# A change to a kernel

A Trainium2 kernel in Tile for eight cores. Each change is traced through the code before it is run; then its result is given, and at the end why.

## The inputs

From the reference program:

~~~python
kernel_name = 'mk_seq_preln_d1_jaxref_r8_125019'
_drawn_inputs = setup_float32
def setup_float32(seed: int=0):
    np.random.seed(seed)
    _w = jnp.asarray
    def _L0_attn_setup():
        import jax, jax.numpy as jnp
        import numpy as np
        B, S, HID = (1, 256, 512)
        NH, NKV = (32, 8)
        HD = HID // NH
        GROUPS = NH // NKV
        ROPE_THETA = 10000.0
        def _rope_cos_sin(seq_len, head_dim, dtype=jnp.float32):
            inv_freq = 1.0 / ROPE_THETA ** (jnp.arange(0, head_dim, 2, dtype=jnp.float32) / head_dim)
            t = jnp.arange(seq_len, dtype=jnp.float32)
            freqs = jnp.outer(t, inv_freq)
            emb = jnp.concatenate([freqs, freqs], axis=-1)
            return (jnp.cos(emb).astype(dtype), jnp.sin(emb).astype(dtype))
        def _rotate_half(x):
            x1, x2 = jnp.split(x, 2, axis=-1)
            return jnp.concatenate([-x2, x1], axis=-1)
        def _apply_rope(x, cos, sin):
            return x * cos[None, None] + _rotate_half(x) * sin[None, None]
        key = jax.random.key(0)
        k1, k2, k3, k4, k5 = jax.random.split(key, 5)
        return {'hidden_states': jax.random.normal(k1, (B, S, HID), jnp.float32), 'Wq': jax.random.normal(k2, (NH * HD, HID), jnp.float32) * 0.02, 'Wk': jax.random.normal(k3, (NKV * HD, HID), jnp.float32) * 0.02, 'Wv': jax.random.normal(k4, (NKV * HD, HID), jnp.float32) * 0.02, 'Wo': jax.random.normal(k5, (HID, NH * HD), jnp.float32) * 0.02}
    _L0_attn_in = _L0_attn_setup()
    def _L0_ffn_setup():
        import jax, jax.numpy as jnp
        import numpy as np
        HIDDEN = 512
        INTER = 1376
        key = jax.random.key(0)
        k0, k1, k2, k3 = jax.random.split(key, 4)
        scale_h = 1.0 / np.sqrt(HIDDEN)
        scale_i = 1.0 / np.sqrt(INTER)
        return {'x': jax.random.normal(k0, (4, 32, HIDDEN), dtype=jnp.float32), 'w_gate': jax.random.normal(k1, (INTER, HIDDEN), dtype=jnp.float32) * scale_h, 'w_up': jax.random.normal(k2, (INTER, HIDDEN), dtype=jnp.float32) * scale_h, 'w_down': jax.random.normal(k3, (HIDDEN, INTER), dtype=jnp.float32) * scale_i}
    _L0_ffn_in = _L0_ffn_setup()
    _d = {'L0_attn_hidden_states': _L0_attn_in['hidden_states'], 'L0_attn_Wq': _L0_attn_in['Wq'], 'L0_attn_Wk': _L0_attn_in['Wk'], 'L0_attn_Wv': _L0_attn_in['Wv'], 'L0_attn_Wo': _L0_attn_in['Wo'], 'L0_ffn_w_gate': _L0_ffn_in['w_gate'], 'L0_ffn_w_up': _L0_ffn_in['w_up'], 'L0_ffn_w_down': _L0_ffn_in['w_down']}
    _x0 = _d['L0_attn_hidden_states']
    _d['L0_attn_hidden_states'] = jax.random.normal(jax.random.fold_in(jax.random.key(0), 1), (2, 1024, 512), dtype=_x0.dtype)
    del _x0
    return _d
def setup_float32(seed=0):
    import zlib
    import numpy as np
    out = dict(_drawn_inputs(seed))
    spreads = {}
    factors = {'L0_attn_Wq': 8.0, 'L0_attn_Wk': 8.0, 'L0_attn_Wv': 2.691, 'L0_attn_Wo': 2.788}
    for name, (base, spread) in spreads.items():
        noise = np.random.default_rng([zlib.crc32(name.encode()), seed]).standard_normal(out[name].shape)
        drawn = base * np.exp(spread * noise) if base else spread * noise
        out[name] = jnp.asarray(drawn.astype(out[name].dtype))
    for name, factor in factors.items():
        out[name] = (out[name] * factor).astype(out[name].dtype)
    return out
def setup_inputs():
    return {k: jnp.asarray(v).astype(jnp.bfloat16) for k, v in setup_float32(0).items()}
~~~

## The kernel

This version passes the check below.

~~~python
from contextlib import ExitStack
import numpy as np
import ml_dtypes
from concourse import bass, mybir
from concourse.libnrt import PhysicalAddress, get_dma_mask_from_physical, logical_to_physical_core_id
F32 = mybir.dt.float32
BF = mybir.dt.bfloat16
FP = mybir.dt.float16
I32 = mybir.dt.int32
AF = mybir.ActivationFunctionType
OP = mybir.AluOpType
AX = mybir.AxisListType
NEG = -1.0e9
GUESS = 28.0
THRESH = 0.2495
GROUPS = [list(range(8))]
def input_shard_spec():
    return {"L0_attn_hidden_states": ("core_a", None, None)}
def _tables():
    inv = 1.0 / 10000.0 ** (np.arange(0, 16, 2, dtype=np.float32) / 16.0)
    t = np.arange(1024, dtype=np.float32)
    fr = np.outer(t, inv)
    cos = np.concatenate([np.cos(fr), np.cos(fr)], -1)
    sin = np.concatenate([-np.sin(fr), np.sin(fr)], -1)
    cs = np.stack([cos, sin], 1).astype(np.float16)
    kcs = np.ascontiguousarray(cs.reshape(8, 128, 2, 16).transpose(1, 2, 0, 3))
    qcs = np.ascontiguousarray(cs.reshape(2, 128, 4, 2, 16).transpose(2, 1, 3, 0, 4))
    v = np.arange(32)
    p = np.arange(128)
    L = np.zeros((4, 128, 128), np.float32)
    for i in range(4):
        m = (4 * v[:, None] + i < p[None]) & (p[None] <= 4 * v[:, None] + i + 4)
        L[i] = np.tile(np.where(m, NEG, 0.0), (4, 1))
    R = np.tile(np.where(v[:, None] >= v[None], 1.0, 0.0), (4, 1))
    tt = np.arange(128)
    kk = np.arange(512)
    M = np.stack([np.where(kk[None] <= 4 * tt[:, None] + i, 0.0, NEG) for i in range(4)])
    pos = 4 * tt[None] + np.arange(4)[:, None]
    sh = np.select([pos < 1, pos < 2, pos < 4, pos < 8, pos < 16, pos < 32], [0.0, 6.0, 11.0, 16.0, 20.0, 24.0], GUESS) / 8.0
    G = np.stack([sh, -sh], -1).astype(np.float32)
    bf = ml_dtypes.bfloat16
    return G, kcs, qcs, L.astype(bf), R.astype(bf), M.astype(bf), np.eye(128, dtype=np.float32)
def kernel(tc, ins, outs):
    nc = tc.nc
    x = ins["L0_attn_hidden_states"]
    wq, wk, wv, wo = (ins["L0_attn_W" + s] for s in "qkvo")
    wg, wu, wd = ins["L0_ffn_w_gate"], ins["L0_ffn_w_up"], ins["L0_ffn_w_down"]
    out = outs[0]
    pid = nc.partition_id()
    own = pid % 4
    G_h, kcs_h, qcs_h, L_h, R_h, M_h, eye = _tables()
    dram = lambda a, n: nc.inline_tensor(a, name=n)
    kcs_d, qcs_d = dram(kcs_h, "kcs_d"), dram(qcs_h, "qcs_d")
    G_d = dram(G_h, "G_d")
    L_d, R_d, M_d = dram(L_h, "L_d"), dram(R_h, "R_d"), dram(M_h, "M_d")
    eyef_d = dram(eye.astype(np.float16), "eyef_d")
    eyeb_d = dram(eye.astype(ml_dtypes.bfloat16), "eyeb_d")
    with ExitStack() as es:
        sb = es.enter_context(tc.sbuf_pool(name="sb", bufs=1))
        wk_ = es.enter_context(tc.sbuf_pool(name="wk", bufs=2))
        pp = es.enter_context(tc.sbuf_pool(name="pp", bufs=6))
        sps = es.enter_context(tc.psum_pool(name="sps", bufs=3))
        spo = es.enter_context(tc.psum_pool(name="spo", bufs=1))
        spm = es.enter_context(tc.psum_pool(name="spm", bufs=1))
        def wide(dt=F32):
            return sps.tile([128, 2, 512 if dt == F32 else 1024], dt, name="S", tag="S")
        def bank(shape, dt=F32, big=False):
            if big:
                return sps.tile(shape, dt, name="S", tag="S")
            return spm.tile(shape, dt, name="mp", tag="misc")
        xT = sb.tile([128, 4, 1024], BF, name="xT")
        wkvT = sb.tile([128, 4, 256], BF, name="wkvT")
        wqT = sb.tile([128, 4, 512], BF, name="wqT")
        woT = sb.tile([128, 4, 512], BF, name="woT")
        wgT = sb.tile([128, 4, 1376], BF, name="wgT")
        wuT = sb.tile([128, 4, 1376], BF, name="wuT")
        wdT = sb.tile([128, 11, 512], BF, name="wdT")
        xo = sb.tile([128, 2, 512], BF, name="xo")
        kcs = sb.tile([128, 2, 8, 16], FP, name="kcs")
        qcs = sb.tile([128, 2, 2, 16], FP, name="qcs")
        Lm = sb.tile([128, 128], BF, name="Lm")
        Rm = sb.tile([128, 32], BF, name="Rm")
        Mk = sb.tile([128, 512], BF, name="Mk")
        idf = sb.tile([128, 128], FP, name="idf")
        idb = sb.tile([128, 128], BF, name="idb")
        onesb = sb.tile([128, 128], BF, name="onesb")
        Gs = sb.tile([128, 2, 2], F32, name="Gs")
        mhalf = sb.tile([128, 4], F32, name="mhalf")
        x0 = x[0]
        xor = x0.rearrange("(c t four) h -> t c (four h)", c=2, four=4)[:, :, bass.ds(own * 512, 512)]
        tiny = sb.tile([128, 1], F32, name="tiny")
        nc.vector.memset(mhalf[:], -0.5)
        nc.vector.memset(tiny[:], 1.0e-37)
        nc.vector.memset(Gs[:, 1, 0:1], GUESS / 8.0)
        nc.vector.memset(Gs[:, 1, 1:2], -GUESS / 8.0)
        hot = sb.tile([128, 512], BF, name="hot")
        junk = sb.tile([128, 4], F32, name="junk")
        nc.vector.memset(onesb[:], 1.0 / 512.0)
        nc.vector.memset(hot[:], 0.0)
        nc.sync.dma_start_transpose(wkvT[:, :, 0:128], wk[:, :])
        nc.sync.dma_start_transpose(xT[:, :, 0:512], x0[0:512, :])
        nc.sync.dma_start_transpose(wqT[:], wq[:, :])
        nc.sync.dma_start_transpose(wkvT[:, :, 128:256], wv[:, :])
        nc.sync.dma_start_transpose(xT[:, :, 512:1024], x0[512:1024, :])
        nc.sync.dma_start(Mk[:], M_d.rearrange("i t k -> t i k")[:, bass.ds(own, 1), :])
        nc.sync.dma_start(Lm[:], L_d.rearrange("i t k -> t i k")[:, bass.ds(own, 1), :])
        nc.sync.dma_start(Rm[:], R_d[:])
        nc.sync.dma_start(idb[:], eyeb_d[:])
        nc.sync.dma_start_transpose(woT[:], wo[:, :])
        nc.sync.dma_start_transpose(wgT[:], wg[:, :])
        nc.sync.dma_start_transpose(wuT[:], wu[:, :])
        nc.sync.dma_start_transpose(wdT[:, 0:10, :], wd[:, 0:1280])
        nc.sync.dma_start_transpose(wdT[:, 10:11, :], wd[:, 1248:1376])
        nc.scalar.dma_start(xo[:, 0:1, :], xor[:, 0:1, :])
        nc.gpsimd.dma_start(idf[:], eyef_d[:])
        nc.gpsimd.dma_start(qcs[:], qcs_d.rearrange("i t a c d -> t i (a c d)")[:, bass.ds(own, 1), :])
        nc.gpsimd.dma_start(kcs[:], kcs_d[:])
        nc.gpsimd.dma_start(xo[:, 1:2, :], xor[:, 1:2, :])
        nc.gpsimd.dma_start(Gs[:, 0:1, :], G_d.rearrange("i t k -> t i k")[:, bass.ds(own, 1), :])
        KT = [sb.tile([128, 2, 512], FP, name=f"KT{b}") for b in range(2)]
        V = [sb.tile([128, 4, 8, 32], BF, name=f"V{b}") for b in range(2)]
        ktok = [sb.tile([128, 4, 8, 32], FP, name=f"ktok{b}") for b in range(2)]
        qtok = [sb.tile([128, 32, 32], FP, name=f"qtok{c}") for c in range(2)]
        qsel = [sb.tile([128, 2, 4, 32], FP, name=f"qsel{c}") for c in range(2)]
        for b in range(2):
            nc.vector.memset(qtok[b][:, :, 16:32], 0.0)
            nc.vector.memset(qsel[b][:, :, :, 16:32], 0.0)
            nc.vector.memset(ktok[b][:, :, :, 17:32], 0.0)
            nc.vector.memset(ktok[b][:, :, :, 16:17], 32.0)
            nc.vector.memset(V[b][:, :, :, 17:32], 0.0)
            nc.vector.memset(V[b][:, :, :, 16:17], 1.0)
        class Stats:
            def __init__(self, n, name):
                self.n = n
                self.st = sb.tile([128, n, 6], F32, name=name + "_st")
                self.mv = sb.tile([128, n, 2], F32, name=name + "_mv")
                self.rs = sb.tile([128, n], F32, name=name + "_rs")
            def bn(self, k, src):
                nc.vector.bn_stats(self.st[:, k, :], src)
            def rstd(self):
                for k in range(self.n):
                    nc.vector.bn_aggr(self.mv[:, k, :], self.st[:, k, :])
                nc.vector.tensor_scalar(self.rs[:], self.mv[:, :, 1], 1e-5, None, OP.add)
                nc.gpsimd.tensor_tensor(self.rs[:], self.rs[:], mhalf[:, 0:self.n], OP.pow)
                return self
        wC = sb.tile([128, 4, 256], FP, name="wkvC")
        def centred(a, eng):
            cs = slice(128 * a, 128 * a + 128)
            mp = wide()
            for c in range(4):
                nc.tensor.matmul(mp[:, 0, 0:128], onesb[:], wkvT[:, c, cs], start=c == 0, stop=c == 3)
            yield
            mean = mp[:, 0, 0:128]
            if eng is nc.gpsimd:
                wm = sb.tile([128, 128], F32, name="wm")
                nc.scalar.copy(wm[:], mean)
                mean = wm[:]
                yield
            eng.tensor_tensor(wC[:, :, cs], wkvT[:, :, cs], mean.unsqueeze(1).to_broadcast([128, 4, 128]), OP.subtract)
        def k_project(b, mp):
            for k in range(4):
                kt = 4 * b + k
                for c in range(4):
                    nc.tensor.matmul(mp[:, k, :], xT[:, c, kt * 128:(kt + 1) * 128], wC[:, c, 0:128], start=c == 0 and k == 0, stop=c == 3, skip_group_check=True)
        kraws = [sb.tile([128, 4, 8, 16], FP, name=f"kraw{b}") for b in range(2)]
        def kv_rope(b, eng):
            kraw = kraws[b]
            t1 = sb.tile([128, 4, 8, 16], FP, name=f"kt1{b}")
            t2 = sb.tile([128, 4, 8, 16], FP, name=f"kt2{b}")
            cos, sin = (kcs[:, a, 4 * b:4 * b + 4, :].unsqueeze(2) for a in range(2))
            eng.tensor_tensor(t1[:], kraw[:], cos.to_broadcast([128, 4, 8, 16]), OP.mult)
            yield
            for d, s in ((slice(0, 8), slice(8, 16)), (slice(8, 16), slice(0, 8))):
                eng.tensor_tensor(t2[:, :, :, d], kraw[:, :, :, s], sin[:, :, :, d].to_broadcast([128, 4, 8, 8]), OP.mult)
                yield
            eng.tensor_tensor(t1[:], t1[:], t2[:], OP.add)
            yield
            for k in range(4):
                eng.tensor_scalar(ktok[b][:, k, :, 0:16], t1[:, k], krs[b][:, k:k + 1], None, OP.mult)
        def k_transpose(b, tp):
            for h in range(2):
                for k in range(4):
                    nc.tensor.transpose(tp[:, h, k, :], ktok[b][:, k, 4 * h:4 * h + 4, :], idf[:])
        sq = [sb.tile([128, 4, 512], BF, name=f"xsq{b}") for b in range(2)]
        krs = [sb.tile([128, 4], F32, name=f"krs{b}") for b in range(2)]
        def square(b, c, eng):
            src = xT[:, c, 512 * b:512 * b + 512]
            if eng is nc.scalar:
                nc.scalar.activation(sq[b][:, c], src, AF.Square)
            else:
                eng.tensor_tensor(sq[b][:, c], src, src, OP.mult)
        def sums(b, a, st):
            for k in range(4):
                for c in range(4):
                    src = sq[b][:, c, k * 128:(k + 1) * 128] if a else xT[:, c, 512 * b + k * 128:512 * b + (k + 1) * 128]
                    nc.tensor.matmul(st[:, b, a, k:k + 1], src, onesb[:, 0:1], start=b == 0 and a == 0 and k == 0 and c == 0, stop=c == 3, skip_group_check=True)
        def krstd(b, st):
            m, rs = sb.tile([128, 4], F32, name=f"km{b}"), krs[b]
            nc.vector.tensor_copy(m[:], st[:, b, 0, :])
            yield
            nc.vector.tensor_tensor(m[:], m[:], m[:], OP.mult)
            yield
            nc.vector.scalar_tensor_tensor(rs[:], st[:, b, 1, :], 1e-5, m[:], OP.add, OP.subtract)
            nc.gpsimd.tensor_tensor(rs[:], rs[:], mhalf[:], OP.pow)
        def v_project(b, mp):
            for k in range(4):
                for c in range(4):
                    nc.tensor.matmul(mp[:, k, :], xT[:, c, 512 * b + k * 128:512 * b + 128 + k * 128], wC[:, c, 128:256], start=c == 0 and k == 0, stop=c == 3, skip_group_check=True)
        def v_out(b, mp):
            for k in range(4):
                nc.scalar.activation(V[b][:, k, :, 0:16], mp[:, k, :].rearrange("p (g d) -> p g d", d=16), AF.Identity, scale=krs[b][:, k:k + 1])
        wq5 = wqT[:].rearrange("p k (h g j d) -> p k h j g d", h=2, g=4, j=4)
        def transpose4(src, dt, idt, name, eng=None):
            tp = bank([128, 4, 128], dt)
            for k in range(4):
                nc.tensor.transpose(tp[:, k, :], src[:, k * 128:(k + 1) * 128], idt[:])
            t = wk_.tile([128, 4, 128], dt, name=name)
            (eng or nc.vector.tensor_copy)(t[:], tp[:])
            yield
            return t
        def q_norm(c, st):
            xn = wk_.tile([128, 512], FP, name="xn")
            nc.vector.tensor_scalar(xn[:], xo[:, c, :], st.mv[:, 0, 0:1], st.rs[:, 0:1], OP.subtract, OP.mult)
            return xn
        def q_project(c, xnT):
            mp = bank([128, 32, 16], F32, True)
            for h in range(2):
                for k in range(4):
                    nc.tensor.matmul(mp[:, 16 * h:16 * h + 16, :].rearrange("p (j g) d -> p j g d", g=4), xnT[:, k, :], wq5[:, k, h],
                                     start=k == 0 and h == 0, stop=k == 3, skip_group_check=True)
            return mp
        def q_out(c, mp, both=True):
            qraw = wk_.tile([128, 32, 16], FP, name="qraw")
            sq = wk_.tile([128, 32, 16], F32, name="sq")
            nc.scalar.copy(qraw[:], mp[:])
            if both:
                nc.scalar.activation(sq[:], mp[:], AF.Square)
            return qraw, sq
        def q_rope(c, qraw):
            q = qtok[c]
            t1 = wk_.tile([128, 32, 16], FP, name="qo1")
            t2 = wk_.tile([128, 32, 16], FP, name="qo2")
            nc.gpsimd.tensor_tensor(t1[:], qraw[:], qcs[:, 0, c, :].unsqueeze(1).to_broadcast([128, 32, 16]), OP.mult)
            yield
            for d, s in ((slice(0, 8), slice(8, 16)), (slice(8, 16), slice(0, 8))):
                nc.vector.tensor_tensor(t2[:, :, d], qraw[:, :, s], qcs[:, 1, c, d].unsqueeze(1).to_broadcast([128, 32, 8]), OP.mult)
            yield
            nc.vector.tensor_tensor(q[:, :, 0:16], t1[:], t2[:], OP.add)
        def q_back(c, sq):
            q, big = qtok[c], c == 0
            n2 = wk_.tile([128, 32], F32, name="n2")
            top = wk_.tile([128, 1], F32, name="top")
            sel = wk_.tile([128, 32], F32, name="sel")
            qs = wk_.tile([128, 2, 4, 64], FP, name="qs")
            nc.vector.tensor_reduce(n2[:], sq[:], AX.X, OP.add)
            nc.vector.tensor_reduce(top[:], n2[:], AX.X, OP.max)
            yield
            nc.vector.scalar_tensor_tensor(qs[:].rearrange("p h j (g d) -> p (h j g) d", d=16), n2[:].unsqueeze(2).to_broadcast([128, 32, 16]), top[:],
                                           q[:, :, 0:16], OP.is_ge, OP.mult)
            nc.vector.tensor_tensor(qs[:, :, 0:2], qs[:, :, 0:2], qs[:, :, 2:4], OP.add)
            nc.vector.tensor_tensor(qsel[c][:, :, :, 0:16], qs[:, :, 0].rearrange("p h (g d) -> p h g d", d=16),
                                    qs[:, :, 1].rearrange("p h (g d) -> p h g d", d=16), OP.add)
            nc.vector.tensor_scalar(sel[:], n2[:], top[:], None, OP.is_ge)
            yield
            tp = bank([128, 2, 128], FP)
            for h in range(2):
                nc.tensor.transpose(tp[:, h, :], qsel[c][:, h], idf[:])
            pass
            qsT = wk_.tile([128, 2, 128], FP, name="qsT")
            nc.vector.tensor_copy(qsT[:], tp[:])
            yield
            mx = wk_.tile([128, 2], F32, name="smx")
            for kb in range(c + 1):
                if kb:
                    yield
                S = spo.tile([128, 512], F32, name="O") if kb else bank([128, 512], F32)
                for h in range(2):
                    nc.tensor.matmul(S[:], qsT[:, h, :], KT[kb][:, h, :], start=h == 0, stop=h == 1)
                if kb == c:
                    tr = wk_.tile([128, 512], BF, name="trash")
                    nc.vector.tensor_tensor_reduce(tr[:], S[:], Mk[:], 1.0, NEG * 4, OP.add, OP.max, mx[:, kb:kb + 1])
                else:
                    nc.vector.tensor_reduce(mx[:, kb:kb + 1], S[:], AX.X, OP.max)
            if c == 1:
                nc.vector.tensor_tensor(mx[:, 0:1], mx[:, 0:1], mx[:, 1:2], OP.max)
            nc.vector.tensor_scalar(mx[:, 0:1], mx[:, 0:1], -1.0 / 32.0, Gs[:, c, 0:1], OP.mult, OP.add)
            nc.vector.tensor_scalar(q[:, :, 16], sel[:], mx[:, 0:1], Gs[:, c, 1:2], OP.mult, OP.add)
            yield
            yield from q_transpose(c, False)
        def q_transpose(c, big):
            q = qtok[c]
            QT = wk_.tile([128, 2, 4, 128], FP, name="QT")
            for h in range(2):
                tp = bank([128, 4, 128], FP, big)
                for j in range(4):
                    nc.tensor.transpose(tp[:, j, :], q[:, 16 * h + 4 * j:16 * h + 4 * j + 4, :], idf[:])
                nc.vector.tensor_copy(QT[:, h], tp[:])
                if h == 0:
                    yield QT
            return QT
        lmin = sb.tile([128, 4], F32, name="lmin")
        lmax = sb.tile([128, 4], F32, name="lmax")
        def flag(rl):
            ok = sb.tile([128, 2, 4], F32, name="flo")
            mn = sb.tile([128, 1], BF, name="flm")
            bad = sb.tile([1, 1], I32, name="flb")
            nc.vector.tensor_reduce(lmin[:, 3:4], rl[:].rearrange("p j g -> p (j g)"), AX.X, OP.min)
            nc.vector.tensor_reduce(lmax[:, 3:4], rl[:].rearrange("p j g -> p (j g)"), AX.X, OP.max)
            yield
            nc.vector.tensor_scalar(ok[:, 0], lmin[:], 1.0e-30, None, OP.is_ge)
            nc.vector.tensor_scalar(ok[:, 1], lmax[:], 1.0e26, None, OP.is_le)
            nc.vector.tensor_reduce(mn[:], ok[:].rearrange("p a k -> p (a k)"), AX.X, OP.min)
            yield
            mp = bank([1, 1], F32, True)
            nc.tensor.matmul(mp[:], mn[:], onesb[:, 0:1], start=True, stop=True)
            yield
            nc.vector.tensor_scalar(bad[:], mp[:], THRESH, None, OP.is_lt)
            yield
            return nc.values_load(bad[0:1, 0:1], min_val=0, max_val=1)
        def true_max(c):
            q = qtok[c]
            nc.vector.memset(q[:, :, 16:17], 0.0)
            QT = run(q_transpose(c, True))
            ml = sb.tile([128, c + 1, 32], F32, name=f"ml{c}")
            for hd in range(32):
                h, j, gg = hd // 16, hd // 4 % 4, hd % 4
                r = slice(32 * gg, 32 * gg + 32)
                for kb in range(c + 1):
                    S = bank([128, 512], F32, True)
                    nc.tensor.matmul(S[:], QT[r, h, j, :], KT[kb][r, h, :], start=True, stop=True, tile_position=(32 * gg, 0), skip_group_check=True)
                    tr = wk_.tile([128, 512], BF, name="trash")
                    if kb == c:
                        nc.vector.tensor_tensor_reduce(tr[:], S[:], Mk[:], 1.0, NEG * 4, OP.add, OP.max, ml[:, kb, hd:hd + 1])
                    else:
                        nc.vector.tensor_reduce(ml[:, kb, hd:hd + 1], S[:], AX.X, OP.max)
            if c == 1:
                nc.vector.tensor_tensor(ml[:, 0, :], ml[:, 0, :], ml[:, 1, :], OP.max)
            nc.vector.tensor_scalar(q[:, :, 16], ml[:, 0, :], -1.0 / 32.0, None, OP.mult)
            return run(q_transpose(c, True))
        class Attention:
            def __init__(self, c, QT, checked=True):
                self.c, self.QT, self.checked = c, QT, checked
                self.A = wk_.tile([128, 32, 16], FP, name="A")
                self.P = {}
                self.ready = 0
                d = 4 * c
                self.rounds = [(h, kts) for h in range(2) for kts in [(k,) for k in range(d + 1)] + [(d + 1, d + 3), (d + 2,)]]
            def W(self, kt):
                return 128 - max(0, 32 * (kt - 4 * self.c))
            def parts(self, kts):
                o = 0
                for kt in kts:
                    W = self.W(kt)
                    yield kt, W, slice(o, o + 4 * W)
                    o += 4 * W
            def scores(self, h, kts, warm=0):
                QT = self.QT
                S2 = [wide() for _ in range(2)]
                for _ in range(warm):
                    nc.tensor.matmul(S2[0][:, 0, :], onesb[:], hot[:], start=True, stop=True, skip_group_check=True)
                diag = kts[0] >= 4 * self.c
                for m in range(2 if diag else 1):
                    for kt, W, cols in self.parts(kts):
                        for gg in range(4):
                            r = slice(32 * gg, 32 * gg + 32)
                            Sv = S2[gg // 2][:, gg % 2, cols].rearrange("p (j w) -> p j w", w=W)
                            if m == 0:
                                nc.tensor.matmul(Sv, KT[kt // 4][r, h, (kt % 4) * 128:(kt % 4 + 1) * 128], QT[r, h, :, 128 - W:128],
                                                 start=kt == kts[0], stop=not diag, tile_position=(32 * gg, 0), skip_group_check=True)
                            else:
                                nc.tensor.matmul(Sv[:, :, 0:32], Lm[r, :], Rm[r, :].unsqueeze(1).to_broadcast([32, 4, 32]),
                                                 start=False, stop=True, tile_position=(32 * gg, 0), skip_group_check=True)
                n = cols.stop
                P = pp.tile([128, 4, 512], BF, name="P")
                self.P[h, kts] = P
                for gp in range(2):
                    nc.scalar.activation(P[:, 2 * gp:2 * gp + 2, 0:n], S2[gp][:, :, 0:n], AF.Exp, scale=0.25)
            def values(self, h, kts):
                if kts[0] == 0:
                    self.O = spo.tile([128, 4, 128], F32, name="O")
                P = self.P.pop((h, kts))
                last = (h, kts) in (self.rounds[-1], self.rounds[len(self.rounds) // 2 - 1])
                for kt, W, cols in self.parts(kts):
                    for gg in range(4):
                        nc.tensor.matmul(self.O[32 * gg:32 * gg + 32, :, 128 - W:128], V[kt // 4][:, kt % 4, 4 * h + gg, :],
                                         P[:, gg, cols].rearrange("p (j w) -> p j w", w=W),
                                         start=kt == 0, stop=last, tile_position=(0, 32 * gg), skip_group_check=True)
                if last:
                    self.Os = wk_.tile([128, 4, 128], BF, name="Os")
                    if self.c == 1 and h == 1:
                        nc.scalar.activation(self.Os[:], self.O[:], AF.Identity, bias=tiny[:])
                    else:
                        nc.vector.tensor_scalar(self.Os[:], self.O[:], 1.0e-37, None, OP.add)
                    return self.normalise(h, self.Os, self.checked)
            def normalise(self, h, Os, checked=True):
                tp = bank([128, 4, 4, 32], BF)
                for j in range(4):
                    nc.tensor.transpose(tp[:, j, :, :], Os[:, j, :], idb[:])
                pass
                rl = wk_.tile([128, 4, 4], F32, name="rli")
                nc.vector.reciprocal(rl[:], tp[:, :, :, 16])
                nc.vector.tensor_tensor(self.A[:, 16 * h:16 * h + 16, :].rearrange("p (g j) d -> p j g d", j=4),
                                        tp[:, :, :, 0:16], rl[:].unsqueeze(3).to_broadcast([128, 4, 4, 16]), OP.mult)
                k = 2 * self.c + h
                if checked and k == 3:
                    self.rl = rl
                elif checked:
                    nc.vector.tensor_reduce(lmin[:, k:k + 1], rl[:].rearrange("p j g -> p (j g)"), AX.X, OP.min)
                    nc.vector.tensor_reduce(lmax[:, k:k + 1], rl[:].rearrange("p j g -> p (j g)"), AX.X, OP.max)
                self.ready += 1
                if False:
                    yield
        down_next = [False]
        ys = [Stats(1, f"sy{c}") for c in range(2)]
        def rest(c, A, yo, tail):
            y = sb.tile([128, 512], F32, name=f"y{c}")
            yn = sb.tile([128, 512], FP, name=f"yn{c}")
            yield from rest_a(c, A, y, yn, tail)
            yield
            if not tail:
                yield
            yield from rest_b(c, y, yn, yo, tail)
        def rest_a(c, A, y, yn, tail):
            AT = yield from transpose4(A[:].rearrange("p h d -> p (h d)"), FP, idf, "AT")
            mp = bank([128, 512], F32, tail)
            if tail:
                nc.tensor.matmul(mp[:], idb[:], xo[:, c, :], start=True, stop=False)
            for k in range(4):
                nc.tensor.matmul(mp[:], AT[:, k, :], woT[:, k, :], start=k == 0 and not tail, stop=k == 3)
            st = ys[c]
            if tail:
                yield
                st.bn(0, mp[:])
                nc.scalar.copy(y[:], mp[:])
                st.rstd()
                yield
            else:
                nc.vector.tensor_tensor(y[:], mp[:], xo[:, c, :], OP.add)
                st.bn(0, y[:])
            if not tail:
                st.rstd()
            mv, rs = st.mv, st.rs
            nc.vector.tensor_scalar(yn[:], y[:], mv[:, 0, 0:1], rs[:, 0:1], OP.subtract, OP.mult)
            yield
        def rest_b(c, y, yn, yo, tail):
            busy[0] = True
            ynT = yield from transpose4(yn, FP, idf, "ynT", None)
            hT = wk_.tile([128, 11, 128], BF, name="hT")
            if not tail:
                nc.vector.memset(wdT[0:32, 10, :], 0.0)
            def gate_up(t0, n):
                busy[0] = True
                if tail:
                    gp = wide()[:].rearrange("p a (m t) -> p a m t", t=128)
                    if t0 < 8:
                        up = spo.tile([128, 4, 128], F32, name="O") if t0 == 0 else bank([128, 4, 128], F32)
                        gp, up = gp[:, 0, 0:n], up[:, 0:n]
                    else:
                        gp, up = (gp[:, i, 0:n] for i in range(2))
                else:
                    S = bank([128, 4, 128])
                    gp, up = S[:, 0:n], S[:, 2:2 + n]
                for w, ps in ((wgT, gp), (wuT, up)):
                    for m in range(n):
                        s = 1248 if t0 + m == 10 else (t0 + m) * 128
                        for k in range(4):
                            nc.tensor.matmul(ps[:, m, :], w[:, k, s:s + 128], ynT[:, k, :],
                                             start=k == 0 and m == 0 and (tail or w is wgT), stop=k == 3, skip_group_check=True)
                return n, gp, up
            def act(t0, n, gp, up):
                th = sb.tile([128, n, 128], BF, name=f"th{c}{t0}{tail}")
                nc.scalar.activation(th[:], gp, AF.Tanh, scale=0.5 if tail else 1.0)
                yield
                a = sb.tile([128, n, 128], BF, name=f"sgb{c}{t0}{tail}")
                nc.vector.scalar_tensor_tensor(a[:], th[:], 1.0, gp, OP.add, OP.mult)
                yield
                if tail:
                    nc.vector.scalar_tensor_tensor(hT[:, t0:t0 + n, :], up, 0.5, a[:], OP.mult, OP.mult)
                else:
                    nc.vector.tensor_tensor(hT[:, t0:t0 + n, :], a[:], up, OP.mult)
            if tail:
                parts = [(t0, gate_up(t0, n)) for t0, n in ((0, 4), (4, 4), (8, 2), (10, 1))]
                for t0, p in parts:
                    run(act(t0, *p))
                mps = [bank([128, 256], F32), spo.tile([128, 256], F32, name="O")]
                for h, ms in ((0, range(11)), (1, range(11))):
                    if True:
                        for m in ms:
                            nc.tensor.matmul(mps[h][:], hT[:, m, :], wdT[:, m, 256 * h:256 * h + 256], start=m == 0, stop=m == 10)
                for h in range(2):
                    hs = slice(256 * h, 256 * h + 256)
                    nc.vector.tensor_tensor(yo[c][:, hs], mps[h][:], y[:, hs], OP.add)
                yield
                return
            else:
                gu = sb.tile([128, 2, 11, 128], BF, name=f"gu{c}")
                acts = lambda a, b: act(a, b - a, gu[:, 0, a:b], gu[:, 1, a:b])
                for t0, n in ((0, 1), (1, 2), (3, 2), (5, 2), (7, 2), (9, 2)):
                    _, gp, up = gate_up(t0, n)
                    nc.vector.tensor_scalar(gu[:, 0, t0:t0 + n], gp, 0.5, None, OP.mult)
                    nc.vector.tensor_copy(gu[:, 1, t0:t0 + n], up)
                    if t0 == 5:
                        run(acts(0, 5))
                    yield
                down_next[0] = True
                yield
            mp = bank([128, 512], F32, True)
            def down(*ms):
                for m in ms:
                    nc.tensor.matmul(mp[:], hT[:, m, :], wdT[:, m, :], start=m == 0, stop=m == 10)
            down(0, 1, 2)
            yield
            a1, a2 = acts(5, 8), acts(8, 11)
            next(a1)
            next(a2)
            down(3, 4)
            yield
            next(a1)
            yield
            run(a1)
            run(a2)
            down(*range(5, 11))
            yield
            nc.vector.tensor_tensor(yo[c], mp[:], y[:], OP.add)
        rc = [sb.tile([128, 8, 512], BF, name=f"rc{c}") for c in range(2)]
        yo = [r[:, 0, :] for r in rc]
        def send(cc, parts):
            for arm in tc.SwitchCoreId([mybir.EngineType.Pool, mybir.EngineType.SP], n=128):
                base = arm.logical - arm.logical % 8
                me = arm.logical % 8
                phys = [logical_to_physical_core_id(base + r, 0, trn_type="TRN2") for r in range(8)]
                masks = [get_dma_mask_from_physical(phys[r], phys[0]) for r in range(8)]
                pa = PhysicalAddress.from_phys(phys[0])
                if not me:
                    cc.wait_entry_barrier(synchronizes=[r[:, 1:8] for r in rc])
                for k, (c, hs) in enumerate(parts):
                    if me:
                        cc.remote_dma(rc[c][:, me, hs], rc[c][:, 0, hs], remote_sem=cc.sems[k], pid=pa.pnc, routing_id=pa.rid, dma_engine_mask=masks[me])
                    else:
                        cc.wait_inc(cc.sems[k], sum(bin(masks[r]).count("1") for r in range(1, 8)), acquire=[rc[c][:, 1:8, hs]])
                        dv = out.rearrange("b (c t i) h -> c t b i h", c=2, i=4)[c]
                        for b in range(2):
                            nc.sync.dma_start(out=dv[:, b, :, hs], in_=rc[c][:, 4 * b:4 * b + 4, hs])
        def run(g):
            while True:
                try:
                    next(g)
                except StopIteration as e:
                    return e.value
        class Filler:
            def __init__(self):
                self.q, self.out, self.urgent, self.held = [], {}, [], None
            def add(self, key, g):
                self.q.append((key, g))
            def step(self):
                if not self.q and not self.urgent:
                    return False
                if self.urgent and not self.held:
                    self.q.insert(0, (None, self.urgent.pop(0)))
                key, g = self.q[0]
                try:
                    self.held = next(g)
                except StopIteration as e:
                    self.out[key] = e.value
                    self.q.pop(0)
                    self.held = None
                return True
            def drain(self):
                while self.step():
                    pass
        ENG = {mybir.EngineType.PE, mybir.EngineType.Activation, mybir.EngineType.DVE, mybir.EngineType.Pool}
        def heat(n, big=False):
            warm = spo.tile([128, 512], F32, name="O") if big is False else bank([128, 512], F32, big is True)
            for _ in range(n):
                nc.tensor.matmul(warm[:], onesb[:], hot[:], start=True, stop=True, skip_group_check=True)
        sx0, sx1 = Stats(1, "sx0"), Stats(1, "sx1")
        def v_block1():
            mp = bank([128, 4, 128])
            v_project(1, mp)
            busy[0] = True
            rb = krs[1][:].unsqueeze(2).unsqueeze(3).to_broadcast([128, 4, 8, 16])
            nc.vector.tensor_tensor(V[1][:, :, :, 0:16], mp[:].rearrange("p k (g d) -> p k g d", d=16), rb, OP.mult)
        def side1(qb):
            heat(3, None)
            yield
            tp = spo.tile([128, 2, 4, 128], FP, name="O")
            k_transpose(1, tp)
            yield
            next(qb)
            nc.vector.tensor_copy(KT[1][:], tp[:].rearrange("p h k t -> p (h k t)"))
            yield
            next(qb)
            next(qb)
            yield
            yield
            fill.out["QT1"] = next(qb)
        es.enter_context(tc.manual_schedule(engines=ENG))
        if True:
            heat(8)
            nc.scalar.activation(junk[:], mhalf[:], AF.Exp)
            sx0.bn(0, xo[:, 0, :])
            sx0.rstd()
            w = centred(0, nc.vector)
            next(w)
            run(w)
            xn0 = q_norm(0, sx0)
            for c in range(4):
                square(0, c, nc.scalar if c % 2 else nc.vector)
            sx1.bn(0, xo[:, 1, :])
            heat(3)
            pk = bank([128, 4, 128], F32, True)
            k_project(0, pk)
            nc.scalar.copy(kraws[0][:].rearrange("p k g d -> p k (g d)"), pk[:])
            t4 = transpose4(xn0, FP, idf, "xnT")
            next(t4)
            st = spo.tile([128, 2, 2, 4], F32, name="O")
            sums(0, 0, st)
            sums(0, 1, st)
            sx1.rstd()
            ks, kr = krstd(0, st), kv_rope(0, nc.vector)
            next(kr)
            next(ks)
            next(kr)
            next(ks)
            next(kr)
            run(ks)
            next(kr)
            xn1 = q_norm(1, sx1)
            xnT0 = run(t4)
            mp0 = q_project(0, xnT0)
            qraw0, sq0 = q_out(0, mp0)
            tp1 = bank([128, 4, 128], FP)
            for k in range(4):
                nc.tensor.transpose(tp1[:, k, :], xn1[:, k * 128:(k + 1) * 128], idf[:])
            qr = q_rope(0, qraw0)
            next(qr)
            run(kr)
            tp = sps.tile([128, 2, 4, 128], FP, name="S", tag="S")
            k_transpose(0, tp)
            xnT1 = wk_.tile([128, 4, 128], FP, name="xnT")
            nc.scalar.copy(xnT1[:], tp1[:])
            for h in range(2):
                nc.scalar.copy(KT[0][:, h], tp[:, h].rearrange("p k t -> p (k t)"))
            w = centred(1, nc.gpsimd)
            next(w)
            next(w)
            run(w)
            qb = q_back(0, sq0)
            next(qb)
            next(qr)
            run(qr)
            next(qb)
            mp1 = q_project(1, xnT1)
            qraw1, sq1 = q_out(1, mp1, False)
            square(1, 0, nc.scalar)
            pk = bank([128, 4, 128], F32, True)
            k_project(1, pk)
            square(1, 3, nc.gpsimd)
            next(qb)
            for c in (1, 2):
                square(1, c, nc.vector)
            qr = q_rope(1, qraw1)
            next(qr)
            nc.scalar.activation(sq1[:], mp1[:], AF.Square)
            nc.scalar.copy(kraws[1][:].rearrange("p k g d -> p k (g d)"), pk[:])
            sums(1, 0, st)
            next(qb)
            pv = bank([128, 4, 128], F32, True)
            v_project(0, pv)
            v_out(0, pv)
            sums(1, 1, st)
            next(qr)
            ks, kr = krstd(1, st), kv_rope(1, nc.vector)
            next(kr)
            QT0 = next(qb)
            att0 = Attention(0, QT0)
            att0.scores(*att0.rounds[0])
            next(ks)
            next(kr)
            next(ks)
            next(kr)
            run(ks)
            run(qb)
            next(kr)
            run(qr)
            qb1 = q_back(1, sq1)
            next(qb1)
            run(kr)
            next(qb1)
        fill = Filler()
        busy = [False]
        fill.add(None, side1(qb1))
        with ExitStack() as es2:
            if True:
                def side0():
                    y = sb.tile([128, 512], F32, name="y0")
                    yn = sb.tile([128, 512], FP, name="yn0")
                    ra = rest_a(0, att0.A, y, yn, False)
                    next(ra)
                    run(qb1)
                    yield
                    run(ra)
                    busy[0] = True
                    yield
                    v_block1()
                    yield
                    yield from rest_b(0, y, yn, yo, False)
                att, lag = att0, []
                pend = []
                for n in range(20):
                    if n == 6:
                        while "QT1" not in fill.out:
                            fill.step()
                        nc.vector.memset(rc[0][0:1, 1, 0:1], 0.0)
                        cc = es2.enter_context(tc.collective(replica_groups=GROUPS, shared_outs=[rc[0][:], rc[1][:]], sems=3))
                        att = att1 = Attention(1, fill.out["QT1"])
                        fill.add("r0", side0())
                    rd = att.rounds[n if n < 6 else n - 6]
                    if n:
                        att.scores(*rd, 0 if busy[0] or n < 7 or n == 13 else 2 if rd[1][0] < 4 else 1)
                    busy[0] = False
                    lag.append((att, rd))
                    g = None
                    if 3 <= n < 6:
                        fill.step()
                    for _ in range((0, 0, 0, 0, 2, 1)[n] if n < 6 else max(0, len(lag) - (2 if 6 < n < 17 else 1))):
                        a, p = lag.pop(0)
                        g = a.values(*p) or g
                    if n >= 6:
                        fill.urgent += pend
                        pend = []
                    if n < 3 or 6 <= n < 19:
                        fill.step()
                    if g is not None:
                        pend.append(g)
                fill.urgent += pend
                g1 = att1.values(*lag[0][1])
                while not down_next[0]:
                    fill.step()
                fill.step()
                run(g1)
                fill.step()
                fill.step()
                y = sb.tile([128, 512], F32, name="y1")
                yn = sb.tile([128, 512], FP, name="yn1")
                ra = rest_a(1, att1.A, y, yn, True)
                ld = flag(att1.rl)
                next(ra)
                next(ra)
                fill.step()
                next(ld)
                next(ra)
                next(ld)
                heat(3, True)
                next(ld)
                run(ra)
                rb = rest_b(1, y, yn, yo, True)
                next(rb)
                heat(2, True)
                next(ld)
                fill.drain()
                run(rb)
                bad = run(ld)
                with tc.If(bad, preferred_fallthrough_block=True, label="slow"):
                    yos = [sb.tile([128, 512], BF, name=f"yos{c}") for c in range(2)]
                    for c in range(2):
                        att = Attention(c, true_max(c), False)
                        for rd in att.rounds:
                            att.scores(*rd)
                            g = att.values(*rd)
                            if g is not None:
                                run(g)
                        run(rest(c, att.A, [t[:] for t in yos], False))
                        nc.gpsimd.tensor_copy(yo[c], yos[c][:])
                send(cc, [(0, slice(0, 512)), (1, slice(0, 256)), (1, slice(256, 512))])
~~~

## The check

Each version is built for the chip and then run in the instruction-level simulator with its race detector on. The run must end, and the outputs must be finite and agree with the reference within bounds. A version can fail by a data race, a semaphore race, a deadlock, NaN or inf, wrong values, a read of memory that it has not written, or a refusal by the build. The simulator fills memory that was never written with NaN and refuses most reads of bytes that still belong to an earlier tile. Tile gives a tile its slot at its first write; tiles of one tag take their slots in the order in which the code first writes them, while other ready work may be reordered; a deadlock over slots is found when the kernel is built.

## Change 1, to the kernel above

~~~diff
--- before.py
+++ after.py
@@ -140,8 +140,7 @@
             def rstd(self):
                 for k in range(self.n):
                     nc.vector.bn_aggr(self.mv[:, k, :], self.st[:, k, :])
-                nc.vector.tensor_scalar(self.rs[:], self.mv[:, :, 1], 1e-5, None, OP.add)
-                nc.gpsimd.tensor_tensor(self.rs[:], self.rs[:], mhalf[:, 0:self.n], OP.pow)
+                nc.gpsimd.tensor_scalar(self.rs[:], self.mv[:, :, 1], 1e-5, -0.5, OP.add, OP.pow)
                 return self
         wC = sb.tile([128, 4, 256], FP, name="wkvC")
         def centred(a, eng):
@@ -385,11 +384,15 @@
                         nc.tensor.matmul(self.O[32 * gg:32 * gg + 32, :, 128 - W:128], V[kt // 4][:, kt % 4, 4 * h + gg, :],
                                          P[:, gg, cols].rearrange("p (j w) -> p j w", w=W),
                                          start=kt == 0, stop=last, tile_position=(0, 32 * gg), skip_group_check=True)
+                final = self.c == 1 and h == 1
+                if final and len(kts) == 2:
+                    self.Os = wk_.tile([128, 4, 128], BF, name="Os")
+                    nc.vector.tensor_scalar(self.Os[:, :, 0:64], self.O[:, :, 0:64], 1.0e-37, None, OP.add)
                 if last:
-                    self.Os = wk_.tile([128, 4, 128], BF, name="Os")
-                    if self.c == 1 and h == 1:
-                        nc.scalar.activation(self.Os[:], self.O[:], AF.Identity, bias=tiny[:])
+                    if final:
+                        nc.scalar.activation(self.Os[:, :, 64:128], self.O[:, :, 64:128], AF.Identity, bias=tiny[:])
                     else:
+                        self.Os = wk_.tile([128, 4, 128], BF, name="Os")
                         nc.vector.tensor_scalar(self.Os[:], self.O[:], 1.0e-37, None, OP.add)
                     return self.normalise(h, self.Os, self.checked)
             def normalise(self, h, Os, checked=True):
@@ -581,7 +584,7 @@
             rb = krs[1][:].unsqueeze(2).unsqueeze(3).to_broadcast([128, 4, 8, 16])
             nc.vector.tensor_tensor(V[1][:, :, :, 0:16], mp[:].rearrange("p k (g d) -> p k g d", d=16), rb, OP.mult)
         def side1(qb):
-            heat(3, None)
+            heat(1, None)
             yield
             tp = spo.tile([128, 2, 4, 128], FP, name="O")
             k_transpose(1, tp)
@@ -717,7 +720,7 @@
                         fill.add("r0", side0())
                     rd = att.rounds[n if n < 6 else n - 6]
                     if n:
-                        att.scores(*rd, 0 if busy[0] or n < 7 or n == 13 else 2 if rd[1][0] < 4 else 1)
+                        att.scores(*rd, 0 if busy[0] or n < 7 or n == 13 else 1)
                     busy[0] = False
                     lag.append((att, rd))
                     g = None
~~~

### Trace

1. The diff, hunk by hunk.
 - Hunk 1: in `Stats.rstd`, a VectorE add into `rs` followed by a GpSimd `pow` against `mhalf` becomes one `nc.gpsimd.tensor_scalar(self.rs[:], self.mv[:, :, 1], 1e-5, -0.5, OP.add, OP.pow)`. It touches `mv`, `rs` and their cross-engine waits.
 - Hunk 2: in `Attention.values`, for c=1, h=1, columns 0:64 of `O` are evacuated by VectorE after the two-tile round, and columns 64:128 by ScalarE after the last round. It touches the `spo` bank "O", the `wk` tag "Os" (two slots) and `self.Os`.
 - Hunk 3: `heat(3, None)` becomes `heat(1, None)` (PSUM tag "misc").
 - Hunk 4: warm matmuls in `scores` become at most 1 instead of 2 (PSUM tag "S").

2. Hunk 1, operands. Every `Stats` in the code has n=1 (`sx0`, `sx1`, `sy0`, `sy1`), so `mv` is [128,1,2], `mv[:, :, 1]` is [128,1] and `rs` is [128,1], all F32 in SBUF. GpSimd cannot reach PSUM, and neither operand is in PSUM. The argument order is that of `nc.vector.tensor_scalar(xn[:], ..., OP.subtract, OP.mult)`: two scalars, then two ops. Does GpSimd take `pow`? The printed `krstd` has `nc.gpsimd.tensor_tensor(rs[:], rs[:], mhalf[:], OP.pow)`, so the engine evaluates that op; that it also takes it with an immediate in the second stage is not stated in the Trainium skill. The value is (var+1e-5)^-0.5, the same as before.

3. Hunk 1, order. Who writes `mv` before the read? `nc.vector.bn_aggr(self.mv[:, k, :], self.st[:, k, :])` fills both entries, so `mv[:,0,1]` is written. The read is by another engine, and Tile derives the semaphore from the tile access. `rs` now has one writer, Pool, and its readers are VectorE in `q_norm` and `rest_a`. The removed VectorE add had no other reader. `mhalf` still feeds `krstd` and the early `junk` activation, so no dangling name results. Does the Pool queue get a wait it cannot meet? At each call the `bn_aggr` is earlier in program order, as the old add was, so no cycle forms.

4. Hunk 2, which rounds. For c=1, d=4, the rounds per h are (0,),(1,),(2,),(3,),(4,),(5,7),(6,). Thus 14 rounds; for c=0 they are (0,),(1,3),(2,), six in all. `final and len(kts) == 2` is met only by h=1, kts=(5,7), round 12. `last` is met by round 13, (6,), where len is 1. So round 12 creates `self.Os` and round 13 uses it. In between no other `values` of the same object runs: at n=19 the pop leaves one entry, so round 12 is served at n=19 and round 13 by `g1 = att1.values(*lag[0][1])`.

5. Are columns 0:64 of `O` finished after (5,7)? `W` gives 128 for kt up to 4, 96 for kt=5, 64 for kt=6, 32 for kt=7. Writes go to `128 - W:128`: kt=5 to 32:128, kt=7 to 96:128, kt=6 to 64:128. The only remaining tile, kt=6, touches 64:128 only. The early read therefore sees final sums. Had kts been (5,6) then (7,), the split at 64 would still have held; the actual order is fine too.

6. Is a read without a `stop` on those columns a fault? `stop=last` was set only on kt=6, which covers 64:128, so columns 0:64 never saw a stop before the change either. The Trainium skill's PSUM page says last_mm has no observable effect on hardware and that hardware allows a synchronised read of a partial sum in mid-group. The kt=6 matmuls have `start=False` (`start=kt == 0`), so bits set by earlier tiles in each quadrant remain and the add continues. VectorE reads do not change the bits.

7. Bank conflict? `O` is [128,4,128] F32 = 2048 bytes, one bank. VectorE reads 0:64 while TensorE is next to write 64:128 of the same bank and quadrants. By address these are disjoint, yet the Trainium skill's PSUM page says a different address in the same bank and quadrant still collides. Is that pair ordered? Both accesses go through the one tile `self.O`, and Tile serialises any same-bank pair of two engines within one tensor. So the kt=6 matmuls wait for the VectorE read, and the ScalarE read waits for those matmuls. VectorE and ScalarE are thereby also apart, being separated by the matmul. The pair is closed by bank-level tracking.

8. Does the new wait make a cycle? VectorE's op depends on the round-12 value matmuls, which depend on the exp of round 12, issued at n=18. TensorE's earlier work at n=19 is `scores` of round 13, whose "S" slots depend on earlier exps. No VectorE instruction ahead in program order depends on kt=6. After n=19 no filler step runs (`6 <= n < 19`), so nothing sits between. Order stays acyclic.

9. "Os" slots. First writes run in order: c0h0, c0h1, c1h0, c1h1, on two slots. c1h1 takes c0h1's slot. c0h1's `values` is popped at n=6 (rounds 3, 4, 5), its `normalise` goes into `pend`, then `urgent` at n=7, so its transposes are issued far before n=19. The first write at n=19 finds a slot whose last readers are earlier. c1h0's slot is the other one. No slot deadlock.

10. Are all bytes of `Os` written before its read? VectorE writes `[:, :, 0:64]`, ScalarE writes `[:, :, 64:128]`, all 128 partitions and 4 j. `normalise` transposes `Os[:, j, :]`, the 128 columns, after both writers by tile dependencies. Both write bf16 to SBUF, where the PSUM narrow-write warning does not apply. The bias `tiny` is [128,1] and memset; VectorE adds the same 1.0e-37.

11. The slow path. `Attention(c, true_max(c), False)` calls `scores` then `values` per round; c=1, h=1 goes through (5,7) first and (6,) next on the same object, so `self.Os` exists. The `run(g)` of c1h0 is done before. For c=0 and for c=1, h=0 the else branch creates its own tile, as before.

12. Hunk 3. `heat(1, None)`: `big is False` is false, so `bank(..., False)` gives "misc"; the loop runs once, so the tile is still written and released. The yields of `side1` are unchanged, so `next(qb)` keeps its count.

13. Hunk 4. `warm` is 0 or 1. The warm matmul writes `S2[0][:, 0, :]` with start and stop, then the kt=kts[0] score matmul, also with start, clears the bank bits again. Round (5,7): kt=5 writes 0:384 with start, kt=7 384:512 on cleared bits, overwriting whatever the bank held. No result depends on the number of warm matmuls, and with 0 the same holds, as at n=13.

14. Weighing. No fault was followed to a failure. The riskiest new access is VectorE's read of `self.O[:, :, 0:64]` beside the kt=6 writes; it is closed by `128 - W:128` with W=64 for the values and by same-bank ordering on the tile for the collision. A small residue rests on the GpSimd two-op `tensor_scalar` with `pow` being accepted. The forecast is that the version passes.

Verdict before the run: it passes the check (chance of passing: 88 in 100).

### Result

The version was refused by the build.

~~~text
AssertionError: tensor_scalar on nc.gpsimd: op0=add and op1=pow must each be one of bypass, add, subtract, mult, max, min, is_equal, is_gt, is_ge, is_le, is_lt, the Pool engine's TENSOR_SCALAR op set (neuron-cc: NCC_IXCG966 "Instruction engine check failed (Pool)"; a bit-vector op pair is a Vector-engine-only form there, NCC_IBIR766). not_equal and the bit-vector ops run on nc.vector.tensor_scalar; divide, pow, mod and abs_max on neither engine's tensor_scalar
~~~

## Trying a fix

The message refuses a `tensor_scalar` on `nc.gpsimd` with op0=add and op1=pow: the Pool engine's TENSOR_SCALAR op set contains add but not pow. Only the new line in `Stats.rstd` has that pair. Step 2 left this support open and leaned on `krstd`, but the `pow` there is a `tensor_tensor`, a different instruction whose op set the message does not restrict. The message also excludes pow on VectorE's `tensor_scalar`, so moving the fused form to that engine is no cure. A repair can keep the add on Pool and take the power through `tensor_tensor` with `mhalf`, which is memset to -0.5 and served the passing version. No other printed `tensor_scalar` uses pow; `krstd` needs no change. The other three hunks are untouched.

~~~diff
--- before.py
+++ after.py
@@ -141,5 +141,6 @@
                 for k in range(self.n):
                     nc.vector.bn_aggr(self.mv[:, k, :], self.st[:, k, :])
-                nc.gpsimd.tensor_scalar(self.rs[:], self.mv[:, :, 1], 1e-5, -0.5, OP.add, OP.pow)
+                nc.gpsimd.tensor_scalar(self.rs[:], self.mv[:, :, 1], 1e-5, None, OP.add)
+                nc.gpsimd.tensor_tensor(self.rs[:], self.rs[:], mhalf[:, 0:self.n], OP.pow)
                 return self
         wC = sb.tile([128, 4, 256], FP, name="wkvC")
~~~

Add is in the listed set, and the power line is the one that the passing version built. Both Pool instructions cover the same [128,1] partitions, and `rs` orders the second after the first, so the values stay as before. No tile or slot is added. The remaining risk is a fault that the refusal hid, chiefly the split evacuation of `O`; its columns 0:64 are final after (5,7) and the bank is ordered by tile tracking, so a pass is likely. Chance of passing: 88 in 100.

The patched version passed the check.

The run confirms that the build accepts the two Pool instructions and that the whole patched version passes the check; it was not run on a chip. The patch cures the fault for the check. It keeps the add and the power on Pool, and gives up the fusion into one instruction and the dropped use of `mhalf`. The other three hunks passed together with it; no run tested one alone.

## Why change 1 failed

The rule comes from the build's message: an op is legal only for the instruction form and the engine whose set holds it. On Pool, add belongs to the `tensor_scalar` set and pow does not.

Before the change, `Stats.rstd` kept within this rule. Its `tensor_scalar` carried the add alone, on VectorE, and the power went through a Pool `tensor_tensor` with `mhalf` as its second operand.

On a chip. The build refuses this version, so no program exists and nothing reaches a chip.

The trace in hindsight. Step 2 went wrong. It asked "Does GpSimd take `pow`?" and answered from `nc.gpsimd.tensor_tensor(rs[:], rs[:], mhalf[:], OP.pow)`, which is a different instruction form; acceptance there says nothing about pow as a scalar op of `tensor_scalar`. Step 14 then carried the open point as a small residue.

The printed code held a strong hint. The original spent a VectorE add, a Pool op and a constant tile, `nc.vector.memset(mhalf[:], -0.5)`, on what one fused line would do, and `krstd` also feeds pow a tensor of -0.5. No `tensor_scalar` in the original kernel uses pow. That pattern suggests a limit of the form, although the full op set appears only in the message.

Step 8 is too broad where it says that after n=19 no filler step runs: `while not down_next[0]:` calls `fill.step()` again after `g1 = att1.values(*lag[0][1])`. No filler step sits between the values of rounds 12 and 13, so its conclusion stands, and hunk 2's lines stay in the patched version.

To carry over. When a change fuses two instructions into one `tensor_scalar` or moves it to another engine, check each op against that engine's set for that instruction form; `pow` accepted in `nc.gpsimd.tensor_tensor` does not make it legal in `nc.gpsimd.tensor_scalar`.
